# A change to a kernel

A Trainium2 kernel in Tile for eight cores. Each change is traced through the code before it is run; then its result is given, and at the end why.

## The inputs

From the reference program:

~~~python
kernel_name = 'mk_decoder_postln_d1_seqx_r4_56c701'
~~~

The reference program's inputs, by name, type and shape, before any split over the cores:

~~~text
x: bfloat16 [1, 2048, 256]
ctx_1024: bfloat16 [1, 1601, 256]
L0_attn_Wq: bfloat16 [64, 256]
L0_attn_Wk: bfloat16 [64, 256]
L0_attn_Wv: bfloat16 [64, 256]
L0_attn_Wo: bfloat16 [256, 64]
L0_xattn_Wq: bfloat16 [256, 1024]
L0_xattn_Wkv: bfloat16 [256, 2048]
L0_xattn_Wout: bfloat16 [1024, 256]
L0_xattn_bout: bfloat16 [256]
L0_ffn_w1_w: bfloat16 [1024, 256]
L0_ffn_w1_s: bfloat16 [1024]
L0_ffn_w2_w: bfloat16 [1024, 256]
L0_ffn_w2_s: bfloat16 [1024]
L0_ffn_h1_w: bfloat16 [1024, 1024]
L0_ffn_h1_s: bfloat16 [1024]
L0_ffn_h2_w: bfloat16 [1024, 1024]
L0_ffn_h2_s: bfloat16 [1024]
L0_ffn_w3_w: bfloat16 [256, 1024]
L0_ffn_w3_s: bfloat16 [256]
~~~

## The kernel

This version passes the check below.

~~~python
import numpy as np
import concourse.bass as bass
import concourse.tile as tile
from concourse import mybir
from concourse.expressions import smin
from concourse.libnrt import ArmIdentity, get_dma_mask_from_physical
BF = mybir.dt.bfloat16
F32 = mybir.dt.float32
AF = mybir.ActivationFunctionType
OP = mybir.AluOpType
ET = mybir.EngineType
AX = ("core_a", "core_b", "hbm")
NCTX = 1601
D = 256
H = 1024
ROWS = 256
CORES = 128
def _bf16(v):
    b = (int(np.float32(v).view(np.uint32)) + 0x8000) & 0xFFFF0000
    return float(np.uint32(b).view(np.float32))
EDEN = (_bf16(1e-6), _bf16(1e-6 - _bf16(1e-6)))
def input_shard_spec():
    return {"x": (None, AX, None), "L0_xattn_Wkv": (AX, None)}
def _table():
    t = np.zeros((8, 16), np.float32)
    for r in range(8):
        t[r, 0:8] = np.arange(8) < r
        t[r, 8] = -float(256 * r - min(256 * r, NCTX - 256))
        t[r, 9] = float(NCTX - 256 * r)
    return t
def kernel(tc, ins, outs):
    nc = tc.nc
    out = outs[0]
    x, ctx = ins["x"], ins["ctx_1024"]
    wq, wk, wv, wo = (ins["L0_attn_W" + c] for c in "qkvo")
    xwkv, xwout, xbout = ins["L0_xattn_Wkv"], ins["L0_xattn_Wout"], ins["L0_xattn_bout"]
    w1, w2, h1, h2, w3 = (ins["L0_ffn_%s_w" % n] for n in ("w1", "w2", "h1", "h2", "w3"))
    s1, s2, sh1, sh2, s3 = (ins["L0_ffn_%s_s" % n] for n in ("w1", "w2", "h1", "h2", "w3"))
    dep_sync = mybir.DependencyInfo(mybir.DependencyClass.Sync, mybir.DependencyReason.DATA)
    table = nc.inline_tensor(_table(), name="rank_table")
    with (
        tc.sbuf_pool(name="sb", bufs=1) as sb,
        tc.psum_pool(name="ps", bufs=1) as pp,
        tc.manual_schedule(engines={ET.PE, ET.Activation, ET.DVE, ET.Pool, ET.SP}),
    ):
        def bank(i, name, dt=F32):
            return pp.tile([128, 512 if dt == F32 else 1024], dt, name=name, tag="b%d" % i, bufs=1)
        def T(shape, dt, name, **kw):
            return sb.tile(shape, dt, name=name, **kw)
        def transpose(dst, src, n=128):
            nc.tensor.transpose(dst, src, ident[:, 0:n])
        dif = T([128, 2, ROWS], F32, "dif")
        nc.gpsimd.iota(dif[:], pattern=[[-128, 2], [1, ROWS]], base=0, channel_multiplier=-1,
                       allow_small_or_imprecise_dtypes=True)
        xo = T([128, 2, D], BF, "xo")
        nc.sync.dma_start(out=xo[:], in_=x[0].rearrange("(j p) d -> p j d", p=128))
        wn = T([128, 3, D], BF, "wn")
        for i, w in enumerate((wk, wv, wq)):
            nc.sync.dma_start(out=wn[0:64, i, :], in_=w[:, :])
        xwv = T([32, H], BF, "xwv")
        nc.gpsimd.dma_start(out=xwv[:], in_=xwkv[:, H : 2 * H])
        xwo = T([128, 8, D], BF, "xwo")
        def load_xwo(eng, a, b):
            eng.dma_start(out=xwo[:, a:b, :], in_=xwout[a * 128 : b * 128, :].rearrange("(b p) d -> p b d", p=128))
        load_xwo(nc.gpsimd, 0, 2)
        load_xwo(nc.gpsimd, 2, 4)
        load_xwo(nc.sync, 4, 8)
        won = T([128, 2, 128], BF, "won")
        nc.sync.dma_start(out=won[:, :, 0:64], in_=wo[:, :].rearrange("(j p) k -> p j k", p=128))
        win = [T([128, 8, D], BF, "win%d" % i) for i in range(2)]
        def load_win(i, a, b):
            return nc.sync.dma_start(out=win[i][:, a:b, :], in_=(w1, w2)[i][a * 128 : b * 128, :].rearrange(
                "(b p) d -> p b d", p=128))
        load_win(0, 0, 2)
        zt = T([128, 512], BF, "zt")
        nc.vector.memset(zt[:], 0.0)
        eps = T([128, 1], F32, "eps")
        nc.vector.memset(eps[:], 1e-5)
        junk = T([128, 1], F32, "junk")
        nc.scalar.activation(junk[:], eps[:], AF.Exp)
        pid = nc.scalar.partition_id()
        tab = T([128, 16], F32, "tab")
        nc.scalar.dma_start(out=tab[:], in_=table[bass.ds(pid, 1), :].to_broadcast([128, 16]))
        ctxa = T([128, 2, D], BF, "ctxa")
        nc.scalar.dma_start(out=ctxa[:], in_=ctx[0, bass.ds(smin(pid * 256, NCTX - 256), 256), :].rearrange(
            "(j p) d -> p j d", p=128))
        nc.vector.memset(wn[64:128], 0.0)
        ident = T([128, 128], BF, "ident")
        nc.vector.tensor_scalar(ident[:], dif[:, 0, 0:128], 0.0, None, op0=OP.is_equal)
        kf = T([128, 2, 128], BF, "kf")
        nc.vector.memset(kf[:, :, 64:128], 0.0)
        vo = T([128, 2, 65], BF, "vo")
        nc.vector.memset(vo[:, :, 64:65], 1.0)
        c128 = T([128, 128], BF, "c128")
        nc.vector.memset(c128[:], 1.0 / 128)
        ones = T([128, 128], BF, "ones")
        nc.vector.memset(ones[:], 1.0)
        nc.vector.memset(won[:, :, 64:128], 0.0)
        xwvT = T([128, 384], BF, "xwvT")
        nc.vector.memset(xwvT[:, 256:384], 0.0)
        qT = T([128, ROWS], BF, "qT")
        nc.vector.memset(qT[64:128, :], 0.0)
        imask = T([128, 8, 128], BF, "imask")
        nc.vector.memset(imask[:], 0.0)
        ex = T([128, 8, 66], BF, "ex")
        nc.vector.memset(ex[64:128, :, :], 0.0)
        bo = T([128, D], BF, "bo")
        nc.vector.memset(bo[:], 0.0)
        scn = T([128, 128], BF, "scn")
        nc.vector.memset(scn[:], 0.0)
        woT = T([65, D + 1], BF, "woT")
        eden = T([128, D + 1], BF, "eden")
        tri = T([128, 128], BF, "tri")
        mhalf = T([128, 1], F32, "mhalf")
        nc.gpsimd.memset(mhalf[:], -0.5)
        nc.sync.dma_start(out=bo[0:1, :], in_=xbout[None, :])
        exc = T([128, 8, 2], BF, "exc")
        M = T([128, 2, D], BF, "M")
        every = [T([128, 8, D], BF, "every%d" % j) for j in range(2)]
        pw = bank(7, "pw")
        def warm(n, cols=128):
            for _ in range(n):
                nc.tensor.matmul(pw[:, 0:cols], zt[:, 0:128], zt[:, 0:cols], start=True, stop=True)
        with tc.collective(
            replica_groups=[list(range(8))], shared_outs=[ex[:], exc[:], M[:]], sems=3
        ) as cc:
            warm(4, 512)
            warm(1)
            xoT = T([128, 2, ROWS], BF, "xoT")
            wT = T([128, 3, 2, 64], BF, "wT")
            px_ = [bank(k, "px_%d" % k, BF) for k in range(2)]
            pwT = [bank(2 + i, "pwT%d" % i, BF) for i in range(3)]
            def wtrans(i):
                for k in range(2):
                    transpose(pwT[i][:, k * 64 : k * 64 + 64], wn[:, i, k * 128 : k * 128 + 128], 64)
                nc.scalar.copy(wT[:, i].rearrange("p k c -> p (k c)"), pwT[i][:, 0:128])
            for k in range(2):
                for j in range(2):
                    transpose(px_[k][:, j * 128 : j * 128 + 128], xo[:, j, k * 128 : k * 128 + 128])
                nc.vector.tensor_copy(xoT[:, k, :], px_[k][:, 0:256])
            wtrans(0)
            warm(2, 176)
            wtrans(1)
            pk, pv = bank(5, "pk"), bank(6, "pv")
            for j in range(2):
                o = pk[:, j * 64 : j * 64 + 64]
                nc.tensor.matmul(o, c128[:], ones[:, 0:64], start=True, stop=False)
                for k in range(2):
                    nc.tensor.matmul(o, xoT[:, k, j * 128 : j * 128 + 128], wT[:, 0, k, :],
                                     start=False, stop=(k == 1))
            warm(1, 160)
            ke = T([128, 128], F32, "ke")
            nc.scalar.activation(ke[:], pk[:, 0:128], AF.Exp, bias=-1.0)
            for j in range(2):
                for k in range(2):
                    nc.tensor.matmul(pv[:, j * 64 : j * 64 + 64], xoT[:, k, j * 128 : j * 128 + 128],
                                     wT[:, 1, k, :], start=(k == 0), stop=(k == 1))
            nc.vector.memset(eden[:], 0.0)
            nc.vector.memset(eden[0:2, D : D + 1], EDEN[1])
            nc.vector.memset(eden[0:1, D : D + 1], EDEN[0])
            nc.vector.memset(woT[:], 0.0)
            nc.vector.memset(woT[64:65, D : D + 1], 1.0)
            nc.scalar.copy(vo[:, :, 0:64], pv[:, 0:128].rearrange("p (j c) -> p j c", j=2))
            nc.vector.scalar_tensor_tensor(kf[:, :, 0:64], ke[:].rearrange("p (j c) -> p j c", j=2), 1.0,
                                           pk[:, 0:128].rearrange("p (j c) -> p j c", j=2),
                                           op0=OP.min, op1=OP.max)
            wtrans(2)
            pS = bank(2, "pS")
            for j in range(2):
                nc.tensor.matmul(pS[:, 0:65], kf[:, j, :], vo[:, j, :], start=(j == 0), stop=(j == 1))
            pxw = bank(3, "pxw", BF)
            for ib in range(8):
                nc.tensor.transpose(pxw[:, ib * 32 : ib * 32 + 32], xwv[:, ib * 128 : ib * 128 + 128],
                                    ident[0:32, 0:32])
            nc.scalar.copy(xwvT[:, 0:256], pxw[:, 0:256])
            rm = T([128, 2], BF, "rm")
            nc.vector.tensor_scalar(rm[:], dif[:, :, 0], tab[:, 8:9], None, op0=OP.is_le)
            pay = T([64, 66], BF, "pay")
            nc.gpsimd.memset(pay[:], 0.0)
            paid = nc.vector.tensor_copy(pay[:, 0:65], pS[0:64, 0:65])
            nc.vector.tensor_scalar(tri[:], dif[:, 0, 0:128], 0.0, None, op0=OP.is_ge)
            sel = T([128, 2, ROWS], BF, "sel")
            nc.vector.tensor_scalar(sel[:], dif[:], tab[:, 8:9], None, op0=OP.is_equal)
            nc.gpsimd.tensor_tensor(imask[:, :, 0:64], ident[:, 0:64].unsqueeze(1).to_broadcast([128, 8, 64]),
                                    tab[:, 0:8].unsqueeze(2).to_broadcast([128, 8, 64]), op=OP.mult)
            cc.remote_dma_broadcast_einops(ex[0:64], pay[:], remote_sem=cc.sems[0], repeat="R p f -> S p R f")
            cc.wait_inc(cc.sems[0], 16, acquire=[ex[:]])
            def behind(load, inst):
                tc.add_manual_dep(load.ins, inst.ins.name, dep_sync, reason="the send goes first")
            behind(load_win(1, 0, 4), paid)
            load_win(0, 2, 4)
            for i, w in enumerate((s1, s2, sh1, sh2)):
                nc.sync.dma_start(out=scn[8 * i : 8 * i + 8, :], in_=w.rearrange("(b p) -> b p", p=128))
            pq = [bank(j, "pq%d" % j) for j in range(2)]
            qe = [T([64, 128], F32, "qe%d" % j) for j in range(2)]
            for j in range(2):
                o = pq[j][0:64, 0:128]
                nc.tensor.matmul(o, c128[:, 0:64], ones[:], start=True, stop=False)
                for k in range(2):
                    nc.tensor.matmul(o, wT[:, 2, k, :], xoT[:, k, j * 128 : j * 128 + 128],
                                     start=False, stop=(k == 1))
                nc.scalar.activation(qe[j][:], pq[j][0:64, 0:128], AF.Exp, bias=-1.0)
            nc.scalar.activation(junk[:], eps[:], AF.Sqrt)
            pkT = bank(4, "pkT", BF)
            for j in range(2):
                transpose(pkT[:, j * 128 : j * 128 + 128], kf[:, j, :])
            kT = T([128, ROWS], BF, "kT")
            for j in range(2):
                nc.vector.scalar_tensor_tensor(qT[0:64, j * 128 : j * 128 + 128], qe[j][:], 1.0,
                                               pq[j][0:64, 0:128], op0=OP.min, op1=OP.max)
            nc.vector.tensor_copy(kT[:], pkT[:, 0:256])
            cperm = ctxa[:].rearrange("p j (c b) -> p j b c", b=2)
            pc = bank(1, "pc")
            ctxT = T([128, 2, 2, ROWS], BF, "ctxT")
            def pc_mm(b):
                for j in range(2):
                    nc.tensor.matmul(pc[:, b * 256 : b * 256 + 256], cperm[:, j, b], sel[:, j, :],
                                     start=(j == 0), stop=(j == 1))
            psum_c = bank(6, "psum_c")
            for b in range(2):
                for j in range(2):
                    nc.tensor.matmul(psum_c[:, b : b + 1], cperm[:, j, b], rm[:, j : j + 1],
                                     start=(j == 0), stop=(j == 1))
            payc = T([128, 2], BF, "payc")
            nc.vector.tensor_copy(payc[:], psum_c[:, 0:2])
            cc.remote_dma_broadcast_einops(exc[:], payc[:], remote_sem=cc.sems[1], repeat="R p f -> S p R f")
            cc.wait_inc(cc.sems[1], 16, acquire=[exc[:]])
            pM = bank(3, "pM")
            def m_rows(bs):
                for ib in bs:
                    nc.tensor.matmul(pM[:, 0:256], xwvT[:, ib * 32 : ib * 32 + 128], xwo[:, ib, :],
                                     start=(ib == 0), stop=(ib == 7))
            m_rows(range(0, 6))
            thr = T([128, 1], F32, "thr")
            nc.vector.tensor_tensor(thr[:], tab[:, 9:10], dif[:, 0, 0:1], op=OP.add)
            late = T([128, ROWS], BF, "late")
            nc.vector.tensor_scalar(late[:], dif[:, 0, :], thr[:], None, op0=OP.is_ge)
            pwo = bank(2, "pwo", BF)
            for j in range(2):
                transpose(pwo[:, j * 128 : j * 128 + 128], won[:, j, :])
            nc.vector.tensor_copy(woT[0:64, 0:D], pwo[0:64, 0:D])
            pa0, pa1 = bank(5, "pa0"), bank(0, "pa1")
            aT = T([128, 3, 128], BF, "aT")
            nc.tensor.matmul(pa0[:, 0:128], kT[:, 0:128], qT[:, 0:128], start=True, stop=True)
            nc.tensor.matmul(pa1[:, 0:128], kT[:, 0:128], qT[:, 128:256], start=True, stop=True)
            nc.tensor.matmul(pa1[:, 128:256], kT[:, 128:256], qT[:, 128:256], start=True, stop=True)
            nc.vector.tensor_tensor(aT[:, 0, :], pa0[:, 0:128], tri[:], op=OP.mult)
            pP = bank(4, "pP")
            for r in range(8):
                nc.tensor.matmul(pP[:, 0:65], imask[:, r, :], ex[:, r, 0:65], start=(r == 0), stop=(r == 7))
            m_rows(range(6, 8))
            mine = T([32, D], BF, "mine")
            mined = nc.scalar.copy(mine[:], pM[0:32, 0:256])
            S = T([128, 65], BF, "S")
            nc.vector.tensor_copy(S[:], pP[:, 0:65])
            nc.vector.tensor_copy(aT[:, 1, :], pa1[:, 0:128])
            nc.vector.tensor_tensor(aT[:, 2, :], pa1[:, 128:256], tri[:], op=OP.mult)
            pc_mm(0)
            pc_mm(1)
            nc.scalar.copy(ctxT[:, 0], pc[:, 0:512].rearrange("p (b s) -> p b s", b=2))
            banks_w = {(0, 0): 2, (1, 0): 1, (0, 1): 6, (1, 1): 5, (0, 2): 2, (1, 2): 1, (0, 3): 6, (1, 3): 5}
            w1T = T([128, 2, H], BF, "w1T")
            w2T = T([128, 2, H], BF, "w2T")
            def glu_weights(i, q, out_dve=False, by=nc.vector.tensor_copy):
                p = bank(banks_w[i, q], "pww", BF)
                for k in range(2):
                    for o in range(2):
                        transpose(p[:, k * 256 + o * 128 : k * 256 + o * 128 + 128],
                                  win[i][:, 2 * q + o, k * 128 : k * 128 + 128])
                args = (w1T, w2T)[i][:, :, q * 256 : q * 256 + 256], p[:, 0:512].rearrange("p (k o) -> p k o", k=2)
                if out_dve:
                    return lambda: by(*args)
                nc.scalar.copy(*args)
            pn = [bank((6, 5)[j], "pn%d" % j) for j in range(2)]
            po = [bank((4, 0)[j], "po%d" % j) for j in range(2)]
            def eden_mm(j):
                nc.tensor.matmul(po[j][:, 0 : D + 1], ones[:], eden[:], start=True, stop=False)
            nc.tensor.matmul(pn[0][0:65, 0:128], S[:], qT[:, 0:128], start=True, stop=False)
            nc.tensor.matmul(pn[0][0:65, 0:128], vo[:, 0, :], aT[:, 0, :], start=False, stop=True)
            eden_mm(0)
            glu_weights(0, 0)
            nc.tensor.matmul(pn[1][0:65, 0:128], S[:], qT[:, 128:256], start=True, stop=False)
            for t in range(2):
                nc.tensor.matmul(pn[1][0:65, 0:128], vo[:, t, :], aT[:, 1 + t, :], start=False, stop=(t == 1))
            meanT = T([128, 2], F32, "meanT")
            nT = [T([65, 128], BF, "nT%d" % j) for j in range(2)]
            eden_mm(1)
            for j in range(2):
                nc.vector.tensor_copy(nT[j][:], pn[j][0:65, 0:128])
                if j == 0:
                    nc.vector.tensor_reduce(meanT[:], exc[:].rearrange("p r c -> p c r"),
                                            axis=mybir.AxisListType.X, op=OP.add)
                nc.tensor.matmul(po[j][:, 0 : D + 1], nT[j][:], woT[:], start=False, stop=True)
            cc.remote_dma_broadcast_einops(M[:], mine[:], remote_sem=cc.sems[2],
                                           repeat="R (q b) d -> S (R q) b d", sizes={"b": 2})
            cc.wait_inc(cc.sems[2], 16, acquire=[M[:]])
        behind(load_win(0, 4, 8), mined)
        load_win(1, 4, 8)
        s3b = T([128, D], BF, "s3b")
        nc.sync.dma_start(out=s3b[:], in_=s3[None, :].to_broadcast([128, D]))
        h1T = T([128, 8, H], BF, "h1T")
        h2T = T([128, 8, H], BF, "h2T")
        w3T = T([128, 8, D], BF, "w3T")
        for w, wT_, a, b in ((h1, h1T, 0, 256), (h1, h1T, 256, 512), (h1, h1T, 512, 1024),
                             (h2, h2T, 0, 512), (h2, h2T, 512, 1024)):
            nc.sync.dma_start_transpose(out=wT_[:, :, a:b], in_=w[a:b, :])
        nc.sync.dma_start_transpose(out=w3T[:], in_=w3[:, :])
        def mean_rows():
            for b in range(2):
                nc.gpsimd.tensor_scalar(ctxT[:, 1, b, :], late[:], meanT[:, b : b + 1], 1.0 / NCTX,
                                        op0=OP.mult, op1=OP.mult)
        x1 = [T([128, D], F32, "x1_%d" % j) for j in range(2)]
        z = [T([128, D], BF, "z%d" % j) for j in range(2)]
        x2 = T([128, 2, D], BF, "x2")
        x2T = T([128, 2, ROWS], BF, "x2T")
        e1, rs = ([T([128, 1], F32, "%s%d" % (n, j)) for j in range(2)] for n in ("e1", "rs"))
        mv, st = {}, {}
        def bn_st(src, tag):
            st[tag] = T([128, 6], F32, tag + "st")
            nc.vector.bn_stats(st[tag][:], src)
        def bn_ag(tag):
            mv[tag] = T([128, 2], F32, tag + "mv")
            nc.vector.bn_aggr(mv[tag][:], st[tag][:])
            return mv[tag][:, 1:2]
        def bn(src, tag, between=None):
            bn_st(src, tag)
            if between:
                between()
            return bn_ag(tag)
        def rsqrt_pool(dst, var, add):
            nc.vector.tensor_scalar(dst[:], var, add, None, op0=OP.add)
            nc.gpsimd.tensor_tensor(dst[:], dst[:], mhalf[:], op=OP.pow)
        def x1_(j):
            nc.vector.scalar_tensor_tensor(x1[j][:], xo[:, j, :], po[j][:, D : D + 1], po[j][:, 0:D],
                                           op0=OP.mult, op1=OP.add)
        def e1_(j):
            nc.scalar.activation(e1[j][:], po[j][:, D : D + 1], AF.Square, scale=float(np.sqrt(1e-5)))
        def z_(j):
            nc.vector.scalar_tensor_tensor(z[j][:], x1[j][:], rs[j][:], px[j][:, 0:256], op0=OP.mult, op1=OP.add)
        def x2_(j):
            nc.vector.tensor_scalar(x2[:, j, :], z[j][:], mv["b%d" % j][:, 0:1], rs[j][:],
                                    op0=OP.subtract, op1=OP.mult)
        def x2T_(j, b, act):
            js = slice(j * 128, j * 128 + 128)
            pt = bank(b, "pt%d" % j, BF)
            for k in range(2):
                transpose(pt[:, k * 128 : k * 128 + 128], x2[:, j, k * 128 : k * 128 + 128])
            (nc.scalar.copy if act else nc.vector.tensor_copy)(x2T[:, :, js], pt[:, 0:256].rearrange("p (k s) -> p k s", k=2))
        px = [bank(3, "px0"), bank(4, "px1")]
        def px_mm(j, h):
            if h == 0:
                nc.tensor.matmul(px[j][:, 0:256], ones[:], bo[:], start=True, stop=False)
            for b in range(2):
                nc.tensor.matmul(px[j][:, 0:256], ctxT[:, h, b, j * 128 : j * 128 + 128], M[:, b, :],
                                 start=False, stop=(h == 1 and b == 1))
        mean_rows()
        x1_(0)
        e1_(0)
        va = bn(x1[0][:], "a0")
        glu_weights(1, 0)
        nc.scalar.activation(rs[0][:], va, AF.Sqrt, bias=e1[0][:])
        glu_weights(0, 1)
        px_mm(0, 0)
        px_mm(0, 1)
        x1_(1)
        e1_(1)
        glu_weights(1, 1)
        px_mm(1, 0)
        px_mm(1, 1)
        nc.vector.reciprocal(rs[0][:], rs[0][:])
        z_(0)
        bn_st(x1[1][:], "a1")
        bn_st(z[0][:], "b0")
        nc.scalar.activation(rs[1][:], bn_ag("a1"), AF.Sqrt, bias=e1[1][:])
        nc.scalar.activation(rs[0][:], bn_ag("b0"), AF.Sqrt, bias=eps[:])
        glu_weights(0, 2)
        glu_weights(1, 2)
        psc = bank(0, "psc", BF)
        transpose(psc[:, 0:32], scn[:], 32)
        sc = T([128, 32], F32, "sc")
        nc.scalar.copy(sc[:], psc[:, 0:32])
        out03 = glu_weights(0, 3, True, nc.scalar.copy)
        out13 = glu_weights(1, 3, True)
        nc.vector.reciprocal(rs[1][:], rs[1][:])
        nc.vector.reciprocal(rs[0][:], rs[0][:])
        x2_(0)
        z_(1)
        warm(6, 256)
        x2T_(0, 3, True)
        bn_st(z[1][:], "b1")
        out03()
        nc.scalar.activation(rs[1][:], bn_ag("b1"), AF.Sqrt, bias=eps[:])
        nc.scalar.activation(junk[:], eps[:], AF.Silu)
        out13()
        nc.vector.reciprocal(rs[1][:], rs[1][:])
        x2_(1)
        order = [0, 4, 2, 1, 6, 5, 3, 7]
        def nb():
            order.append(order.pop(0))
            return order[-1]
        ha = T([128, 8, ROWS], BF, "ha")
        hb = T([128, 8, ROWS], BF, "hb")
        hc = T([128, 8, ROWS], BF, "hc")
        def glu_mm(os, s, between=None):
            ps = [bank(nb(), "pg%d" % i) for i in range(2)]
            at = {o: slice(n * 128, n * 128 + 128) for n, o in enumerate(os)}
            for o in os:
                if between and o == os[-2]:
                    between()
                for p, wT_ in zip(ps, (w1T, w2T)):
                    for k in range(2):
                        nc.tensor.matmul(p[:, at[o]], wT_[:, k, o * 128 : o * 128 + 128],
                                         x2T[:, k, s], start=(k == 0), stop=(k == 1))
            def finish():
                for o in os:
                    sg = T([128, 128], F32, "sg", tag="sg", bufs=8)
                    nc.scalar.activation(sg[:], ps[0][:, at[o]], AF.Silu, scale=sc[:, o : o + 1])
                    nc.vector.scalar_tensor_tensor(ha[:, o, s], ps[1][:, at[o]], sc[:, 8 + o : 9 + o], sg[:],
                                                   op0=OP.mult, op1=OP.mult)
            return finish
        def hidden_mm(ph, wT_, src, o, s):
            for k in range(8):
                nc.tensor.matmul(ph, wT_[:, k, o * 128 : o * 128 + 128], src[:, k, s], start=(k == 0), stop=(k == 7))
        def hidden_out(ph, dst, so, o, s):
            nc.scalar.activation(dst[:, o, s], ph, AF.Gelu, scale=sc[:, so + o : so + o + 1])
        def hidden(wT_, src, dst, so, os, s):
            for o in os:
                ph = bank(nb(), "ph")[:, 0 : s.stop - s.start]
                hidden_mm(ph, wT_, src, o, s)
                hidden_out(ph, dst, so, o, s)
        def last(cc, j):
            py = bank(nb(), "py")[:, 0:256]
            nc.tensor.matmul(py, ident[:], x2[:, j, :], start=True, stop=False)
            for k in range(8):
                nc.tensor.matmul(py, hc[:, k, j * 128 : j * 128 + 128], w3T[:, k, :], start=False, stop=(k == 7))
            r3 = T([128, 1], F32, "r3%d" % j)
            var = bn(py, "c%d" % j)
            if j:
                nc.scalar.activation(r3[:], var, AF.Sqrt, bias=eps[:])
                nc.vector.reciprocal(r3[:], r3[:])
            else:
                rsqrt_pool(r3, var, 1e-5)
            y = every[j][:, 0, :] if j else T([128, D], BF, "y")[:]
            nc.vector.tensor_scalar(y, py, mv["c%d" % j][:, 0:1], r3[:], op0=OP.subtract, op1=OP.mult)
            if j == 0:
                cc.remote_dma_broadcast_einops(every[j][:], y, remote_sem=cc.sems[j], repeat="R p f -> S p R f")
                cc.wait_inc(cc.sems[j], 16, acquire=[every[j][:]])
            else:
                nc.scalar.dma_start(out=out[0].rearrange("(r j p) d -> j p r d", r=8, p=128)[j][:, 0, :], in_=y)
                gather(cc, cc.sems[j], every[j])
            rows = out[0].rearrange("(r j p) d -> j p r d", r=8, p=128)[j]
            if j == 0:
                nc.sync.dma_start(out=rows, in_=every[j][:])
            else:
                nc.sync.dma_start(out=rows[:, 1:8, :], in_=every[j][:, 1:8, :])
        def gather(cc, sem, dst):
            where = {ArmIdentity(k, n=CORES).logical: ArmIdentity(k, n=CORES).pa for k in range(CORES)}
            for arm in tc.SwitchCoreId([ET.Pool], n=CORES):
                rank = arm.logical % 8
                root = where[arm.logical - rank]
                if rank == 0:
                    peers = [where[arm.logical + r] for r in range(1, 8)]
                    cc.wait_inc(sem, sum(get_dma_mask_from_physical(p.phys, root.phys).bit_count() for p in peers),
                                acquire=[dst[:]])
                else:
                    cc.remote_dma(dst[:, rank, :], dst[:, 0, :], remote_sem=sem, pid=root.pnc, routing_id=root.rid,
                                  dma_engine_mask=get_dma_mask_from_physical(arm.pa.phys, root.phys))
        half = [slice(0, 128), slice(128, 256)]
        g0 = [glu_mm(range(4), half[0]), glu_mm(range(4, 8), half[0], lambda: x2T_(1, 7, False))]
        for g in range(2):
            g0[g]()
            g0.append(glu_mm(range(4 * g, 4 * g + 4), half[1]))
        for g in range(2):
            g0[2 + g]()
        hidden(h1T, ha, hb, 16, range(8), half[0])
        hidden(h1T, ha, hb, 16, range(8), half[1])
        nc.vector.memset(every[1][:, 1:8, :], 0.0)
        nc.vector.tensor_tensor(w3T[:], w3T[:], s3b[:].unsqueeze(1).to_broadcast([128, 8, D]), op=OP.mult)
        with tc.collective(
            replica_groups=[list(range(8))], shared_outs=[every[0][:], every[1][:]], sems=2
        ) as cc:
            hidden(h2T, hb, hc, 24, range(8), half[0])
            last(cc, 0)
            hidden(h2T, hb, hc, 24, range(8), half[1])
            nc.scalar.activation(junk[:], eps[:], AF.Sqrt)
            last(cc, 1)
~~~

## The check

Each version is built for the chip and then run in the instruction-level simulator with its race detector on. The run must end, and the outputs must be finite and agree with the reference within bounds. A version can fail by a data race, a semaphore race, a deadlock, NaN or inf, wrong values, a read of memory that it has not written, or a refusal by the build. The simulator fills memory that was never written with NaN and refuses most reads of bytes that still belong to an earlier tile. Tile gives a tile its slot at its first write; tiles of one tag take their slots in the order in which the code first writes them, while other ready work may be reordered; a deadlock over slots is found when the kernel is built.

## Change 1, to the kernel above

~~~diff
--- before.py
+++ after.py
@@ -72,6 +72,7 @@
             return nc.sync.dma_start(out=win[i][:, a:b, :], in_=(w1, w2)[i][a * 128 : b * 128, :].rearrange(
                 "(b p) d -> p b d", p=128))
         load_win(0, 0, 2)
+        load_win(1, 0, 2)
         zt = T([128, 512], BF, "zt")
         nc.vector.memset(zt[:], 0.0)
         eps = T([128, 1], F32, "eps")
@@ -82,8 +83,6 @@
         tab = T([128, 16], F32, "tab")
         nc.scalar.dma_start(out=tab[:], in_=table[bass.ds(pid, 1), :].to_broadcast([128, 16]))
         ctxa = T([128, 2, D], BF, "ctxa")
-        nc.scalar.dma_start(out=ctxa[:], in_=ctx[0, bass.ds(smin(pid * 256, NCTX - 256), 256), :].rearrange(
-            "(j p) d -> p j d", p=128))
         nc.vector.memset(wn[64:128], 0.0)
         ident = T([128, 128], BF, "ident")
         nc.vector.tensor_scalar(ident[:], dif[:, 0, 0:128], 0.0, None, op0=OP.is_equal)
@@ -139,6 +138,8 @@
                     transpose(px_[k][:, j * 128 : j * 128 + 128], xo[:, j, k * 128 : k * 128 + 128])
                 nc.vector.tensor_copy(xoT[:, k, :], px_[k][:, 0:256])
             wtrans(0)
+            nc.scalar.dma_start(out=ctxa[:], in_=ctx[0, bass.ds(smin(pid * 256, NCTX - 256), 256), :].rearrange(
+                "(j p) d -> p j d", p=128))
             warm(2, 176)
             wtrans(1)
             pk, pv = bank(5, "pk"), bank(6, "pv")
@@ -165,14 +166,14 @@
                                            pk[:, 0:128].rearrange("p (j c) -> p j c", j=2),
                                            op0=OP.min, op1=OP.max)
             wtrans(2)
-            pS = bank(2, "pS")
-            for j in range(2):
-                nc.tensor.matmul(pS[:, 0:65], kf[:, j, :], vo[:, j, :], start=(j == 0), stop=(j == 1))
             pxw = bank(3, "pxw", BF)
             for ib in range(8):
                 nc.tensor.transpose(pxw[:, ib * 32 : ib * 32 + 32], xwv[:, ib * 128 : ib * 128 + 128],
                                     ident[0:32, 0:32])
             nc.scalar.copy(xwvT[:, 0:256], pxw[:, 0:256])
+            pS = bank(2, "pS")
+            for j in range(2):
+                nc.tensor.matmul(pS[:, 0:65], kf[:, j, :], vo[:, j, :], start=(j == 0), stop=(j == 1))
             rm = T([128, 2], BF, "rm")
             nc.vector.tensor_scalar(rm[:], dif[:, :, 0], tab[:, 8:9], None, op0=OP.is_le)
             pay = T([64, 66], BF, "pay")
@@ -187,10 +188,11 @@
             cc.wait_inc(cc.sems[0], 16, acquire=[ex[:]])
             def behind(load, inst):
                 tc.add_manual_dep(load.ins, inst.ins.name, dep_sync, reason="the send goes first")
-            behind(load_win(1, 0, 4), paid)
-            load_win(0, 2, 4)
-            for i, w in enumerate((s1, s2, sh1, sh2)):
-                nc.sync.dma_start(out=scn[8 * i : 8 * i + 8, :], in_=w.rearrange("(b p) -> b p", p=128))
+            pM = bank(3, "pM")
+            def m_rows(bs):
+                for ib in bs:
+                    nc.tensor.matmul(pM[:, 0:256], xwvT[:, ib * 32 : ib * 32 + 128], xwo[:, ib, :],
+                                     start=(ib == 0), stop=(ib == 7))
             pq = [bank(j, "pq%d" % j) for j in range(2)]
             qe = [T([64, 128], F32, "qe%d" % j) for j in range(2)]
             for j in range(2):
@@ -201,6 +203,7 @@
                                      start=False, stop=(k == 1))
                 nc.scalar.activation(qe[j][:], pq[j][0:64, 0:128], AF.Exp, bias=-1.0)
             nc.scalar.activation(junk[:], eps[:], AF.Sqrt)
+            m_rows(range(0, 8))
             pkT = bank(4, "pkT", BF)
             for j in range(2):
                 transpose(pkT[:, j * 128 : j * 128 + 128], kf[:, j, :])
@@ -209,6 +212,15 @@
                 nc.vector.scalar_tensor_tensor(qT[0:64, j * 128 : j * 128 + 128], qe[j][:], 1.0,
                                                pq[j][0:64, 0:128], op0=OP.min, op1=OP.max)
             nc.vector.tensor_copy(kT[:], pkT[:, 0:256])
+            mine = T([32, D], BF, "mine")
+            mined = nc.vector.tensor_copy(mine[:], pM[0:32, 0:256])
+            cc.remote_dma_broadcast_einops(M[:], mine[:], remote_sem=cc.sems[2],
+                                           repeat="R (q b) d -> S (R q) b d", sizes={"b": 2})
+            cc.wait_inc(cc.sems[2], 16, acquire=[M[:]])
+            for i in range(2):
+                behind(load_win(i, 2, 4), mined)
+            for i, w in enumerate((s1, s2, sh1, sh2)):
+                nc.sync.dma_start(out=scn[8 * i : 8 * i + 8, :], in_=w.rearrange("(b p) -> b p", p=128))
             cperm = ctxa[:].rearrange("p j (c b) -> p j b c", b=2)
             pc = bank(1, "pc")
             ctxT = T([128, 2, 2, ROWS], BF, "ctxT")
@@ -225,16 +237,10 @@
             nc.vector.tensor_copy(payc[:], psum_c[:, 0:2])
             cc.remote_dma_broadcast_einops(exc[:], payc[:], remote_sem=cc.sems[1], repeat="R p f -> S p R f")
             cc.wait_inc(cc.sems[1], 16, acquire=[exc[:]])
-            pM = bank(3, "pM")
-            def m_rows(bs):
-                for ib in bs:
-                    nc.tensor.matmul(pM[:, 0:256], xwvT[:, ib * 32 : ib * 32 + 128], xwo[:, ib, :],
-                                     start=(ib == 0), stop=(ib == 7))
-            m_rows(range(0, 6))
             thr = T([128, 1], F32, "thr")
             nc.vector.tensor_tensor(thr[:], tab[:, 9:10], dif[:, 0, 0:1], op=OP.add)
             late = T([128, ROWS], BF, "late")
-            nc.vector.tensor_scalar(late[:], dif[:, 0, :], thr[:], None, op0=OP.is_ge)
+            nc.gpsimd.tensor_scalar(late[:], dif[:, 0, :], thr[:], None, op0=OP.is_ge)
             pwo = bank(2, "pwo", BF)
             for j in range(2):
                 transpose(pwo[:, j * 128 : j * 128 + 128], won[:, j, :])
@@ -248,9 +254,6 @@
             pP = bank(4, "pP")
             for r in range(8):
                 nc.tensor.matmul(pP[:, 0:65], imask[:, r, :], ex[:, r, 0:65], start=(r == 0), stop=(r == 7))
-            m_rows(range(6, 8))
-            mine = T([32, D], BF, "mine")
-            mined = nc.scalar.copy(mine[:], pM[0:32, 0:256])
             S = T([128, 65], BF, "S")
             nc.vector.tensor_copy(S[:], pP[:, 0:65])
             nc.vector.tensor_copy(aT[:, 1, :], pa1[:, 0:128])
@@ -291,17 +294,13 @@
                     nc.vector.tensor_reduce(meanT[:], exc[:].rearrange("p r c -> p c r"),
                                             axis=mybir.AxisListType.X, op=OP.add)
                 nc.tensor.matmul(po[j][:, 0 : D + 1], nT[j][:], woT[:], start=False, stop=True)
-            cc.remote_dma_broadcast_einops(M[:], mine[:], remote_sem=cc.sems[2],
-                                           repeat="R (q b) d -> S (R q) b d", sizes={"b": 2})
-            cc.wait_inc(cc.sems[2], 16, acquire=[M[:]])
-        behind(load_win(0, 4, 8), mined)
-        load_win(1, 4, 8)
         s3b = T([128, D], BF, "s3b")
         nc.sync.dma_start(out=s3b[:], in_=s3[None, :].to_broadcast([128, D]))
         h1T = T([128, 8, H], BF, "h1T")
         h2T = T([128, 8, H], BF, "h2T")
         w3T = T([128, 8, D], BF, "w3T")
-        for w, wT_, a, b in ((h1, h1T, 0, 256), (h1, h1T, 256, 512), (h1, h1T, 512, 1024),
+        for w, wT_, a, b in ((w1, w1T, 512, 768), (w2, w2T, 512, 768), (w1, w1T, 768, 1024), (w2, w2T, 768, 1024),
+                             (h1, h1T, 0, 256), (h1, h1T, 256, 512), (h1, h1T, 512, 1024),
                              (h2, h2T, 0, 512), (h2, h2T, 512, 1024)):
             nc.sync.dma_start_transpose(out=wT_[:, :, a:b], in_=w[a:b, :])
         nc.sync.dma_start_transpose(out=w3T[:], in_=w3[:, :])
@@ -310,10 +309,11 @@
                 nc.gpsimd.tensor_scalar(ctxT[:, 1, b, :], late[:], meanT[:, b : b + 1], 1.0 / NCTX,
                                         op0=OP.mult, op1=OP.mult)
         x1 = [T([128, D], F32, "x1_%d" % j) for j in range(2)]
-        z = [T([128, D], BF, "z%d" % j) for j in range(2)]
+        z = [T([128, D], F32, "z%d" % j) for j in range(2)]
         x2 = T([128, 2, D], BF, "x2")
         x2T = T([128, 2, ROWS], BF, "x2T")
-        e1, rs = ([T([128, 1], F32, "%s%d" % (n, j)) for j in range(2)] for n in ("e1", "rs"))
+        e1, rs, sg, sg2, cv, v, g, av, mw = ([T([128, 1], F32, "%s%d" % (n, j)) for j in range(2)] for n in (
+            "e1", "rs", "sg1", "sg2", "cv", "v", "g", "av", "mw"))
         mv, st = {}, {}
         def bn_st(src, tag):
             st[tag] = T([128, 6], F32, tag + "st")
@@ -335,11 +335,27 @@
                                            op0=OP.mult, op1=OP.add)
         def e1_(j):
             nc.scalar.activation(e1[j][:], po[j][:, D : D + 1], AF.Square, scale=float(np.sqrt(1e-5)))
-        def z_(j):
-            nc.vector.scalar_tensor_tensor(z[j][:], x1[j][:], rs[j][:], px[j][:, 0:256], op0=OP.mult, op1=OP.add)
+        def px_stats(j):
+            bn_st(px[j][:, 0:256], "p%d" % j)
+            bn_ag("p%d" % j)
+            nc.vector.tensor_scalar(g[j][:], mv["p%d" % j][:, 1:2], 1e-5, None, op0=OP.add)
+        def sigma(j):
+            nc.scalar.activation(sg[j][:], mv["a%d" % j][:, 1:2], AF.Sqrt, bias=e1[j][:])
+            nc.scalar.activation(sg2[j][:], sg[j][:], AF.Copy, scale=2.0 / D)
+        def cov(j):
+            a = mv["a%d" % j]
+            nc.vector.tensor_tensor(v[j][:], a[:, 1:2], e1[j][:], op=OP.add)
+            nc.vector.scalar_tensor_tensor(z[j][:], x1[j][:], a[:, 0:1], px[j][:, 0:256], op0=OP.subtract,
+                                           op1=OP.mult, accum_out=cv[j][:])
+            nc.vector.scalar_tensor_tensor(av[j][:], v[j][:], g[j][:], a[:, 1:2], op0=OP.mult, op1=OP.add)
+        def sigma2(j):
+            nc.scalar.activation(rs[j][:], cv[j][:], AF.Sqrt, scale=sg2[j][:], bias=av[j][:])
+            nc.scalar.activation(mw[j][:], mv["p%d" % j][:, 0:1], AF.Identity, scale=sg[j][:],
+                                 bias=mv["a%d" % j][:, 0:1])
         def x2_(j):
-            nc.vector.tensor_scalar(x2[:, j, :], z[j][:], mv["b%d" % j][:, 0:1], rs[j][:],
-                                    op0=OP.subtract, op1=OP.mult)
+            nc.vector.scalar_tensor_tensor(z[j][:], px[j][:, 0:256], sg[j][:], x1[j][:], op0=OP.mult, op1=OP.add)
+            nc.vector.reciprocal(rs[j][:], rs[j][:])
+            nc.vector.tensor_scalar(x2[:, j, :], z[j][:], mw[j][:], rs[j][:], op0=OP.subtract, op1=OP.mult)
         def x2T_(j, b, act):
             js = slice(j * 128, j * 128 + 128)
             pt = bank(b, "pt%d" % j, BF)
@@ -354,45 +370,35 @@
                 nc.tensor.matmul(px[j][:, 0:256], ctxT[:, h, b, j * 128 : j * 128 + 128], M[:, b, :],
                                  start=False, stop=(h == 1 and b == 1))
         mean_rows()
+        px_mm(0, 0)
+        px_mm(0, 1)
+        px_stats(0)
         x1_(0)
         e1_(0)
-        va = bn(x1[0][:], "a0")
-        glu_weights(1, 0)
-        nc.scalar.activation(rs[0][:], va, AF.Sqrt, bias=e1[0][:])
-        glu_weights(0, 1)
-        px_mm(0, 0)
-        px_mm(0, 1)
-        x1_(1)
-        e1_(1)
-        glu_weights(1, 1)
+        bn(x1[0][:], "a0")
+        sigma(0)
         px_mm(1, 0)
         px_mm(1, 1)
-        nc.vector.reciprocal(rs[0][:], rs[0][:])
-        z_(0)
-        bn_st(x1[1][:], "a1")
-        bn_st(z[0][:], "b0")
-        nc.scalar.activation(rs[1][:], bn_ag("a1"), AF.Sqrt, bias=e1[1][:])
-        nc.scalar.activation(rs[0][:], bn_ag("b0"), AF.Sqrt, bias=eps[:])
-        glu_weights(0, 2)
-        glu_weights(1, 2)
-        psc = bank(0, "psc", BF)
+        glu_weights(1, 0)
+        cov(0)
+        sigma2(0)
+        glu_weights(0, 1)
+        glu_weights(1, 1)
+        psc = bank(2, "psc", BF)
         transpose(psc[:, 0:32], scn[:], 32)
         sc = T([128, 32], F32, "sc")
         nc.scalar.copy(sc[:], psc[:, 0:32])
-        out03 = glu_weights(0, 3, True, nc.scalar.copy)
-        out13 = glu_weights(1, 3, True)
-        nc.vector.reciprocal(rs[1][:], rs[1][:])
-        nc.vector.reciprocal(rs[0][:], rs[0][:])
         x2_(0)
-        z_(1)
         warm(6, 256)
         x2T_(0, 3, True)
-        bn_st(z[1][:], "b1")
-        out03()
-        nc.scalar.activation(rs[1][:], bn_ag("b1"), AF.Sqrt, bias=eps[:])
+        x1_(1)
+        e1_(1)
+        bn(x1[1][:], "a1")
+        sigma(1)
+        px_stats(1)
+        cov(1)
+        sigma2(1)
         nc.scalar.activation(junk[:], eps[:], AF.Silu)
-        out13()
-        nc.vector.reciprocal(rs[1][:], rs[1][:])
         x2_(1)
         order = [0, 4, 2, 1, 6, 5, 3, 7]
         def nb():
~~~

### Trace

1. Hunks in order.
- `load_win(1, 0, 2)` joins the early SP loads (win1 blocks 0-1).
- The `ctxa` load moves on the ACT queue from before the collective to after `wtrans(0)`.
- `pS` (bank 2) moves after `pxw` (bank 3).
- `load_win(1, 0, 4)`, `load_win(0, 2, 4)` and the `scn` loads leave their old place. `pM` (bank 3), all eight `m_rows`, `mine` (now copied by DVE), the M send on `sems[2]`, the two `load_win(i, 2, 4)` and the `scn` loads now stand before `pc`.
- `late` moves from DVE to Pool.
- `load_win(0/1, 4, 8)` goes; four `dma_start_transpose` fill `w1T`/`w2T` columns 512:1024.
- `z` becomes F32; [128,1] tiles `sg, sg2, cv, v, g, av, mw` appear.
- The second LayerNorm is computed from statistics of `px` and `x1`; `psc` moves from bank 0 to 2; glu blocks q=2,3 leave PE.

2. Weight coverage. Does every column of `w1T` and `w2T` have a writer? `glu_weights(i, q)` reads win blocks 2q and 2q+1. The calls are (0,0), (1,0), (0,1), (1,1), so blocks 0..3. Blocks 0-1 come from the early loads, 2-3 from `behind(load_win(i, 2, 4), mined)`. Blocks 4-7 are never loaded and no remaining call reads them. Columns 0:512 come from the copies, 512:768 and 768:1024 from the transposes.

3. Transposed layout. PE form: `w1T[p,k,q*256+o*128+c] = w1[(2q+o)*128+c, k*128+p]`. The DMA form with h1, `wT_[:, :, a:b]` from `w[a:b, :]`, must give `hT[p,k,o] = h[o, k*128+p]`, since `hidden_mm` contracts `src[:, k, s]` with it. For w1 the input is [256,256] and the output [128,2,256], the same mapping with k of 2. Row 600, feature 200 goes to p=72, k=1, column 600 in both. The data is two-byte, the destination is SBUF, the queue is SP, and 256 rows are a multiple of 16: these meet the limits that the Trainium skill gives for DMA transposes. All of them share one stream, SP.

4. `ctxa`. Its readers, `psum_c` and `pc_mm`, come later in the code. `pid` was made on ACT before. The load sits behind one ACT copy that needs `wn` and `ident`, none of which needs `ctxa`. No cycle.

5. M path. `xwvT[:, ib*32 : ib*32+128]`: ib=0 reads 0:128, ib=3 reads 96:224, ib=7 reads 224:352, inside the 384 columns written by the copy (0:256) and memset (256:384). Flags are start at 0, stop at 7, one group in bank 3. Bank 3 goes `pwT1`, `pxw`, `pM`, `px0`, `pt0`; each predecessor's last reader stands before the next first write. `mined` on DVE reads one PSUM operand. The send still maps 32 rows as q=16, b=2, so 8*16 = 128 partitions of M.

6. Could the sends deadlock across cores? Each core now sends `ex`, M, then `exc`, with waits on `sems[0]`, `sems[2]`, `sems[1]`. If a wait holds Pool, what it needs is every peer's preceding send. The M send needs `mined`, hence `xwo` and `xwv`, all loaded by earlier queue entries. The `exc` send needs `payc`, from `ctxa`, `rm` and DVE work before it; none reads M or a later Pool result. `imask` on Pool precedes the first send. Every core has the same order, and the three semaphores stay distinct with 16 each. Closed.

7. SP blocked behind `mined`: `load_xwo(nc.sync, 4, 8)` was issued earlier, and `scn` behind it is needed only by `psc`. The `late` writer on Pool comes after the `exc` wait; `thr` comes from DVE, after `payc`, and does not need a later Pool result. `mean_rows` reads `late` on Pool with `meanT` from DVE. The operands are SBUF only, so Pool may touch them; partitions stay on their own cores. The Trainium skill does not list a refusal of `is_ge` there.

8. Other banks.
- b4: `pwT2`, `pkT`, `pP`, `po0`, `px1`. `px_mm(1, 0)` needs `x1_(0)` and `e1_(0)`, both written earlier in the code. `x1_(0)` on DVE waits for `px_stats(0)`, which needs only `px_mm(0, 1)`, earlier on PE. No cycle.
- b2: `pww(0,0)`, `psc`, then pg. b1: `pc`, `pww(1,0)`. b6: `pn0`, `pww(0,1)`. b5: `pn1`, `pww(1,1)`.
- b0: `po1` now lives until `x1_(1)`, `e1_(1)`. That is why `psc` left bank 0. The first `glu_mm` takes banks 0 and 4; `x2_(1)` reads `px1` before it in the code, and its chain needs no later PE work.
- b3: `pt0` follows `x2_(0)`, the last reader of `px0`.

9. Engine order at the tail. DVE `x2_(0)` waits for ACT `sigma2(0)`, which needs `cov(0)`, earlier on DVE. ACT then copies `pt0` after PE transposes `x2[0]`. Next come DVE `x1_(1)`, ACT `e1_(1)` and `sigma(1)`, `px_stats(1)`, `cov(1)`, `sigma2(1)`, `x2_(1)`. Each wait points backwards.

10. Algebra. Before: z = x1/σ + px with σ² = var_a + e1, then normalised with eps 1e-5. Scaled by σ: z' = x1 + σ·px and the denominator is sqrt(var(z') + 1e-5·σ²). Expanded: var_a + 2σ·cov + σ²(var_p + 1e-5). The code has `v`=σ², `g`=var_p+1e-5, `av`=v·g+var_a, `sg2`=2σ/256, `cv`=Σ(x1−mean_a)·px = 256·cov. One centred factor suffices. So `rs` = sqrt(cv·sg2+av) matches, and `mw` = σ·mean_p + mean_a is the mean of z'. F32 `z` holds the unnormalised scale; the radicand stays positive through the eps term.

11. Is `accum_out` a sum? With `op1=OP.mult`, a product reduction would break `cv`. The Trainium skill describes an accumulator output but does not state its reduction for this instruction; the printed factor `2.0 / D` fits only a sum. This remains the uncertain point and cannot be settled from the lines.

12. Operands and names. `cov` and `x2_` each have one PSUM tensor, with x1 in SBUF. ACT scale and bias pointers are [128,1] F32, which the Trainium skill allows for any function. `sg` inside `finish` is local; the later `for g in range(2)` rebinds `g` only after the last `px_stats`. `cv` is written before `sigma2`, and `mv["p.."]` before `cov`. SBUF growth is about 1.5 KiB.

13. Transposes beside remote traffic: they stay after the first collective block and before the second one. The added ones share the SP stream with h1 and keep that position, and Tile orders transposes against remote sends.

14. Weighing. No race, missing writer, cycle or wrong index appears. The riskiest new access is the accumulated covariance `cv`, closed algebraically by `scale=2.0 / D`, with its reduction kind as the residual doubt. `late` on Pool is a smaller one. The forecast is a pass.

Verdict before the run: it passes the check (chance of passing: 82 in 100).

### Result

The version passed the check.

## Why change 1 passed

A near version deadlocked:

~~~text
concourse.bass_interp.DeadlockException: Deadlock detected!
Tile psc_446 (needed by I-447, InstMatmult from kernel.py::51) is waiting for a slot of tag 'b0' of pool 'ps' (bufs=1); all of that tag's slots are held by po1_335.
If the tiles on a line above must be live at the same time, raise bufs= for their tag or give some of them another tag.
Core 0, ins I-449, InstTensorCopy from kernel.py::390 deadlocked waiting for instruction I-447, InstMatmult from kernel.py::51 to complete in instruction I-449
Core 0, ins I-453, InstMatmult from kernel.py::122 deadlocked waiting for instruction I-447, InstMatmult from kernel.py::51 to start in instruction I-453
[cut]
~~~

From that version to this one:

~~~diff
--- before.py
+++ after.py
@@ -385,5 +385,5 @@
         glu_weights(0, 1)
         glu_weights(1, 1)
-        psc = bank(0, "psc", BF)
+        psc = bank(2, "psc", BF)
         transpose(psc[:, 0:32], scn[:], 32)
         sc = T([128, 32], F32, "sc")
~~~

The easiest place to break was PSUM bank 0. Tag `b0` has one slot (`bufs=1`), and `po[1]`, named `po1`, holds it until its last readers, `x1_(1)` and `e1_(1)`. This change moves both below `psc`, behind `x2_(0)` and `x2T_(0, 3, True)`. The line that keeps it right is `psc = bank(2, "psc", BF)`.

In the near version the line was `bank(0, "psc", BF)`. Its message says that `psc_446`, needed by I-447, waits for tag `b0`, held by `po1_335`, and that I-449, an InstTensorCopy, waits for I-447. I-449 comes from line 390, which by the hunk's line numbers is `nc.scalar.copy(sc[:], psc[:, 0:32])`. `e1_(1)` stands behind that copy on the same in-order ScalarE queue, so the copy waits for the transpose, the transpose for the slot, and the slot for `e1_(1)`. The I-453 line, from line 122, is the next matmul, a `warm` one, held behind the transpose.

Bank 2 has no such loop: its earlier tile `pww` from `glu_weights(0, 0)` is last read by a ScalarE copy that stands well before the `sc` copy.

In the first kernel `psc` stood in bank 0 safely, because `x1_(1)` and `e1_(1)` came before it. The rule comes from the message, `bufs=1` and the code order that `tc.manual_schedule` fixes on ScalarE.

The trace in hindsight. Step 8 decided it: `po1` "now lives until `x1_(1)`, `e1_(1)`", so `psc` had to leave bank 0. It did not spell out the loop through the `sc` copy ahead of `e1_(1)` on ScalarE, which the near run exposes. 

Step 6 rested on a guess, "If a wait holds Pool": by default `wait_inc` executes nothing and holds no engine, so its conclusion stands more easily. Step 11 left open whether `accum_out` sums; agreement within bounds supports a sum in the simulator, and the build and the run accept step 7's `is_ge` on Pool. Neither is settled for a chip, where this version was not run.

To carry over. When a reorder moves the last readers of a single-slot PSUM tile later, check each tile that reuses its tag: those readers must not stand behind that tile's own reader on an engine whose order `manual_schedule` fixes.
